# A change to a kernel

A Trainium2 kernel in Tile for eight cores. Each change is traced through the code before it is run; then its result is given, and at the end why.

## The inputs

From the reference program:

~~~python
kernel_name = 'mk_adaln_ffn_d1_seqx_r4_ca6032'
~~~

The reference program's inputs, by name, type and shape, before any split over the cores:

~~~text
x: bfloat16 [8, 512, 256]
cond_256: bfloat16 [8, 64]
L0_cond_q_right: bfloat16 [4, 64]
L0_cond_spectral_gate: bfloat16 [1, 1, 1, 64]
L0_ffn_W_in: bfloat16 [256, 256]
L0_ffn_b_in: bfloat16 [256]
L0_ffn_W_gate: bfloat16 [256, 8]
L0_ffn_b_gate: bfloat16 [8]
L0_ffn_W1: bfloat16 [8, 256, 1024]
L0_ffn_b1: bfloat16 [8, 1024]
L0_ffn_W2: bfloat16 [8, 1024, 256]
L0_ffn_b2: bfloat16 [8, 256]
L0_ffn_W_out: bfloat16 [256, 256]
L0_ffn_b_out: bfloat16 [256]
~~~

## The kernel

This version passes the check below.

~~~python
import concourse.bass as bass
import concourse.tile as tile
from concourse import mybir
from concourse.kernels.custom_comms.operand import DstId, remote_transfer
from concourse.libnrt import PhysicalAddress, get_dma_mask_from_physical, logical_to_physical_core_id
BF = mybir.dt.bfloat16
F16 = mybir.dt.float16
F32 = mybir.dt.float32
I32 = mybir.dt.int32
ALU = mybir.AluOpType
ACT = mybir.ActivationFunctionType
AX = mybir.AxisListType
NG = 8
CAP = 512
PIECES = [(0, 0, 64), (0, 64, 128), (1, 0, 128), (2, 0, 128), (3, 0, 128)]
NROT = 4
LSEL = [(0, 0, 5, 4, 1), (1, 4, 10, 2, 1), (1, 1, 10, 2, -1), (2, 7, 1, 2, 1), (2, 2, 11, 2, -1), (3, 9, 3, 2, 1), (3, 3, 3, 2, -1)]
RSEL = [(0, 0, 5, 4, 1), (1, 1, 13, 2, 1), (1, 4, 7, 2, -1), (2, 2, 5, 2, 1), (2, 8, 5, 2, -1), (3, 3, 6, 2, 1), (3, 6, 6, 2, -1)]
def input_shard_spec():
    return {"x": (("core_a", "core_b", "hbm"), None, None)}
def kernel(tc, ins, outs):
    nc = tc.nc
    out = outs[0]
    ins = {k: v[:] for k, v in ins.items()}
    x = ins["x"]
    V, S, G, PE, SP = nc.vector, nc.scalar, nc.gpsimd, nc.tensor, nc.sync
    with (
        tc.sbuf_pool(name="const", bufs=1) as cp,
    ):
        with tc.manual_schedule():
            r13 = cp.tile([13, 64], BF, name="r13")
            x_sb = cp.tile([128, 4, 256], BF, name="x_sb")
            win = cp.tile([128, 2, 256], BF, name="win")
            wgate = cp.tile([128, 2, 8], BF, name="wgate")
            rows = cp.tile([1, 264], BF, name="rows")
            bout = cp.tile([1, 256], BF, name="bout")
            b1 = cp.tile([8, 1024], BF, name="b1")
            b2 = cp.tile([8, 256], BF, name="b2")
            wout = cp.tile([128, 2, 256], BF, name="wout")
            half = cp.tile([128, 2], F32, name="half")
            V.memset(half[:], -0.5)
            warm = cp.tile([128, 1], F32, name="warm")
            SP.dma_start(out=r13[0:8], in_=ins["cond_256"])
            S.dma_start(out=r13[8:12], in_=ins["L0_cond_q_right"])
            SP.dma_start(out=win[:], in_=ins["L0_ffn_W_in"].rearrange("(k p) c -> p k c", p=128))
            S.dma_start(out=r13[12:13], in_=ins["L0_cond_spectral_gate"].rearrange("a b c d -> (a b c) d"))
            SP.dma_start(out=x_sb[:], in_=x[0].rearrange("(i p) d -> p i d", p=128))
            S.activation(warm[:], half[:, 0:1], ACT.Exp)
            S.dma_start(out=wgate[:], in_=ins["L0_ffn_W_gate"].rearrange("(k p) c -> p k c", p=128))
            SP.dma_start(out=rows[:, 0:256], in_=ins["L0_ffn_b_in"].unsqueeze(0))
            SP.dma_start(out=rows[:, 256:264], in_=ins["L0_ffn_b_gate"].unsqueeze(0))
            SP.dma_start(out=b1[:], in_=ins["L0_ffn_b1"])
            S.dma_start(out=b2[:], in_=ins["L0_ffn_b2"])
            S.dma_start(out=bout[:], in_=ins["L0_ffn_b_out"].unsqueeze(0))
            every = [cp.tile([128, 7, 256], BF, name=f"every{i}") for i in range(4)]
            yo = [cp.tile([128, 256], BF, name=f"yo{i}") for i in range(4)]
            xb = cp.tile([128, 4, 256], F32, name="xb")
            W1 = cp.tile([128, 8 * 2048], BF, name="w1")
            W2 = cp.tile([128, 8 * 2048], BF, name="w2")
            ident = cp.tile([128, 128], BF, name="ident")
            V.memset(ident[:], 0.0)
            G.affine_select(out=ident[:], in_=ident[:], pattern=[[-1, 128]], compare_op=ALU.not_equal, fill=1.0, base=0, channel_multiplier=1)
            ones = cp.tile([128, 128], BF, name="ones")
            V.memset(ones[:], 1.0)
            sm = cp.tile([13, 45], BF, name="sm")
            V.memset(sm[:], 0.0)
            for base, row0, table in ((16, 8, RSEL), (0, 0, LSEL)):
                for k, st, step, n, sign in table:
                    v = sm[:, base + st : base + st + step * (n - 1) + 1 : step]
                    V.tensor_scalar_mul(v, ident[0:13, row0 + k : row0 + k + 1].to_broadcast([13, n]), float(sign))
            V.tensor_copy(sm[:, 33:45], ident[0:13, 0:12])
            V.tensor_copy(sm[:, 32:33], ident[0:13, 12:13])
            identd = cp.tile([128, 64], BF, name="identd")
            V.tensor_add(identd[:], ident[:, 0:64], ident[:, 64:128])
            tri = cp.tile([128, 128], BF, name="tri")
            G.affine_select(out=tri[:], in_=ones[:], pattern=[[1, 128]], compare_op=ALU.is_gt, fill=0.0, base=0, channel_multiplier=-1)
            rc = cp.tile([128, 4, 152], BF, name="rc")
            ra = rc[:, :, 0:24].rearrange("p i (e c) -> p i e c", c=3)
            G.memset(rc[:, :, 24:], 0.0)
            G.iota(ra[:, :, :, 0], pattern=[[128, 4], [0, 8]], base=0, channel_multiplier=0, allow_small_or_imprecise_dtypes=True)
            G.iota(ra[:, :, :, 1], pattern=[[0, 4], [0, 8]], base=0, channel_multiplier=1, allow_small_or_imprecise_dtypes=True)
            id2 = cp.tile([3, 2], BF, name="id2")
            V.tensor_add(id2[:, 0:1], ident[0:3, 0:1], ident[0:3, 1:2])
            V.tensor_copy(id2[:, 1:2], ident[0:3, 2:3])
            t_sb = cp.tile([128, 4, 256], BF, name="t_sb")
            bias = cp.tile([128, 336], F32, name="bias")
            bcol = bias[:, 0:80].rearrange("p (t e) -> p t e", e=8)
            rr = [cp.tile([3, CAP], BF, name=f"rr{q}") for q in range(4)]
            for q in range(4):
                V.memset(rr[q][:], 0.0)
            weff = cp.tile([128, 2, 256], BF, name="weff")
            with tc.psum_pool(name="ps", bufs=1) as pp:
                def ps(shape, dt, tag):
                    return pp.tile(shape, dt, name=tag, tag=tag)
                def warm_up(tag, n):
                    to = ps([128, 512], F32, tag)
                    for _ in range(n):
                        PE.matmul(to[:], lhsT=ones[:], rhs=ones[:].unsqueeze(1).to_broadcast([128, 4, 128]), start=True, stop=True)
                warm_up("c1", 6)
                pq = ps([128, 61], F32, "b0")
                for h in range(2):
                    o = pq[64 * h : 64 * h + 64]
                    PE.matmul(o[:, 0:8], lhsT=r13[:], rhs=sm[:, 16:32].rearrange("p (k j h) -> p h k j", h=2, j=2)[:, h], start=True, stop=True)
                    PE.matmul(o[:, 8:24], lhsT=r13[:], rhs=sm[:, 0:16], start=True, stop=True)
                    PE.matmul(o[:, 24:37], lhsT=r13[:], rhs=sm[:, 32:45], start=True, stop=True)
                    PE.matmul(o[:, 37:45], lhsT=r13[:], rhs=sm[:, 0:16].rearrange("p (k h j) -> p h k j", h=2, j=4)[:, h], start=True, stop=True)
                    PE.matmul(o[:, 45:61], lhsT=r13[:], rhs=sm[:, 16:32], start=True, stop=True)
                cf = cp.tile([128, 61], F32, name="cf")
                V.tensor_copy(cf[:], pq[:])
                sq = cp.tile([128, 12], F32, name="sq")
                ss = cp.tile([128, 2], F32, name="ss")
                V.tensor_mul(sq[:], cf[:, 25:37], cf[:, 25:37])
                prod = cp.tile([128, 2, 2, 4, 4], F32, name="prod")
                V.tensor_mul(
                    prod[:, 0],
                    cf[:, 8:24].rearrange("p (i k) -> p i k", k=4).unsqueeze(1).to_broadcast([128, 2, 4, 4]),
                    cf[:, 0:8].rearrange("p (k j) -> p j k", j=2).unsqueeze(2).to_broadcast([128, 2, 4, 4]),
                )
                V.reduce_sum(ss[:, 0:1], sq[:, 0:8], axis=AX.X)
                V.reduce_sum(ss[:, 1:2], sq[:, 8:12], axis=AX.X)
                V.tensor_mul(
                    prod[:, 1],
                    cf[:, 37:45].rearrange("p (i k) -> p i k", k=4).unsqueeze(2).to_broadcast([128, 2, 4, 4]),
                    cf[:, 45:61].rearrange("p (k j) -> p j k", j=4).unsqueeze(1).to_broadcast([128, 2, 4, 4]),
                )
                V.tensor_scalar_add(ss[:], ss[:], 1e-8)
                rs = cp.tile([128, 2], F32, name="rs")
                G.tensor_tensor(out=rs[:], in0=ss[:], in1=half[:], op=ALU.pow)
                ios = cp.tile([128, 1024], F16, name="ios")
                G.iota(ios[:], pattern=[[1, 1024]], base=1, channel_multiplier=0, allow_small_or_imprecise_dtypes=True)
                G.dma_start(out=wout[:], in_=ins["L0_ffn_W_out"].rearrange("(k p) c -> p k c", p=128))
                iot = cp.tile([128, 512], F16, name="iot")
                G.iota(iot[:], pattern=[[1, 512]], base=0, channel_multiplier=0, allow_small_or_imprecise_dtypes=True)
                ee = [cp.tile([128, 2, CAP], BF, name=f"ee{q}") for q in range(2)]
                for q in range(2):
                    G.memset(ee[q][:], 0.0)
                A = cp.tile([128, 16], F32, name="A")
                V.reduce_sum(A[:], prod[:].rearrange("p a b c k -> p (a b c) k"), axis=AX.X)
                winT = cp.tile([128, 2, 256], BF, name="winT")
                pt = ps([128, 512], BF, "b1")
                for c in range(2):
                    for k in range(2):
                        PE.transpose(pt[:, 256 * c + 128 * k : 256 * c + 128 * k + 128], win[:, k, 128 * c : 128 * c + 128], ident[:])
                S.copy(winT[:].rearrange("p a b -> p (a b)"), pt[:])
                xT = cp.tile([128, 2, 512], BF, name="xT")
                def transpose_x(k):
                    pt = ps([128, 512], BF, f"a{k}")
                    for i in range(4):
                        PE.transpose(pt[:, 128 * i : 128 * i + 128], x_sb[:, i, 128 * k : 128 * k + 128], ident[:])
                    return pt
                pt2 = [None] * 3
                def start_t(q, tag, n):
                    pt2[q] = ps([128, n, 256], F32, tag)
                    PE.matmul(pt2[q][:], lhsT=ones[0:1, :], rhs=rows[:, 0:256].unsqueeze(1).to_broadcast([1, n, 256]), start=True, stop=False)
                pt = transpose_x(0)
                V.tensor_copy(xT[:, 0, :], pt[:])
                start_t(1, "d1", 1)
                scl = cp.tile([128, 1], F32, name="scl")
                V.scalar_tensor_tensor(out=scl[:], in0=rs[:, 0:1], scalar=rs[:, 1:2], in1=cf[:, 24:25], op0=ALU.mult, op1=ALU.mult)
                AA = cp.tile([128, 16], F32, name="AA")
                V.tensor_scalar_mul(AA[:], A[:], scl[:])
                pg = ps([128, 4, 8], F32, "c0")
                for h in range(2):
                    for j in range(4):
                        for c in range(2):
                            PE.matmul(pg[64 * h : 64 * h + 64, j, :], lhsT=winT[:, c, 64 * j : 64 * j + 64], rhs=wgate[:, c, :], start=(c == 0), stop=(c == 1))
                wg1 = cp.tile([128, 4, 8], F32, name="wg1")
                S.copy(wg1[:], pg[:])
                pt = transpose_x(1)
                S.copy(xT[:, 1, :], pt[:])
                pbi = ps([128, 2, 128], F32, "b1")
                for c in range(2):
                    PE.matmul(pbi[:, c, :], lhsT=rows[:, 128 * c : 128 * c + 128], rhs=ones[0:1, :], start=True, stop=True)
                binc = cp.tile([128, 2, 128], BF, name="binc")
                S.copy(binc[:], pbi[:])
                start_t(0, "a0", 2)
                lg = ps([128, 4, 8], F32, "b0")
                PE.matmul(lg[:], lhsT=ones[0:1, :], rhs=rows[:, 256:264].unsqueeze(1).to_broadcast([1, 4, 8]), start=True, stop=False)
                pd = ps([128, 336], F32, "d0")
                PE.matmul(pd[:, 80:336], lhsT=ones[0:1, :], rhs=bout[:], start=True, stop=True)
                for t in range(10):
                    src = b1[:, 128 * t : 128 * t + 128] if t < 8 else b2[:, 128 * t - 1024 : 128 * t - 896]
                    PE.matmul(pd[:, 8 * t : 8 * t + 8], lhsT=src, rhs=ident[0:8, 0:8], start=True, stop=True)
                warm_up("c1", 3)
                prw = cp.tile([128, 2, 8, 4], F32, name="prw")
                V.tensor_mul(
                    prw[:],
                    AA[:, 0:8].rearrange("p (k j) -> p k j", j=4).unsqueeze(2).to_broadcast([128, 2, 8, 4]),
                    wg1[:].rearrange("p j e -> p e j").unsqueeze(1).to_broadcast([128, 2, 8, 4]),
                )
                wlf = cp.tile([128, 2, 8], F32, name="wlf")
                wl = cp.tile([128, 2, 2, 8], BF, name="wl")
                with nc.allow_low_precision("the second term holds what the first one's rounding leaves"):
                    V.reduce_sum(wl[:, 0], prw[:], axis=AX.X)
                V.reduce_sum(wlf[:], prw[:], axis=AX.X)
                V.tensor_sub(wl[:, 1], wlf[:], wl[:, 0])
                Tb = cp.tile([128, 8, 64], BF, name="Tb")
                for n in range(8):
                    if n in (1, 4, 7):
                        S.mul(Tb[:, n, :], identd[:], AA[:, 8 + n : 9 + n])
                    else:
                        V.tensor_scalar_mul(Tb[:, n, :], identd[:], AA[:, 8 + n : 9 + n])
                S.copy(bias[:], pd[:])
                Tbv = Tb[:].rearrange("p (k j) d -> p k (j d)", k=2)
                for i in range(4):
                    for k in range(2):
                        for q in range(2):
                            PE.matmul(lg[:, i, :], lhsT=xT[:, k, 128 * i : 128 * i + 128], rhs=wl[:, q, k, :], start=False, stop=False)
                for c in range(2):
                    PE.matmul(lg[:], lhsT=binc[:, c, :], rhs=wgate[:, c, :].unsqueeze(1).to_broadcast([128, 4, 8]), start=False, stop=(c == 1))
                pw = ps([128, 2, 256], F32, "c0")
                for j in range(2):
                    for k in range(2):
                        PE.matmul(pw[:, j, :], lhsT=Tbv[:, k, 128 * j : 128 * j + 128], rhs=win[:, k, :], start=(k == 0), stop=(k == 1))
                srt = cp.tile([128, 4, 8], F32, name="srt")
                for i in range(4):
                    V.max(out=srt[:, i, :], in_=lg[:, i, :])
                mask = cp.tile([128, 4, 8], BF, name="mask")
                V.tensor_tensor(mask[:], lg[:], srt[:, :, 1:2].to_broadcast([128, 4, 8]), op=ALU.is_ge)
                dl = cp.tile([128, 4, 8], F32, name="dl")
                V.tensor_sub(dl[:], lg[:], srt[:, :, 0:1].to_broadcast([128, 4, 8]))
                ex = cp.tile([128, 4, 8], F32, name="ex")
                S.copy(weff[:], pw[:])
                S.activation(ex[:], dl[:], ACT.Exp)
                G.tensor_mul(ra[:, :, :, 2], ex[:], mask[:])
                se = [cp.tile([128, 4, CAP], BF, name=f"se{q}") for q in range(3)]
                def shapes(eng, counts=None):
                    name = eng.engine.name
                    regs = [eng.alloc_register(f"n{e}_{name}") for e in range(8)]
                    one = eng.alloc_register(f"one_{name}")
                    eng.reg_mov(one, 1)
                    for c in range(0, 8 if counts is None else 32, 8):
                        eng.reg_load(regs, (icnt if counts is None else counts)[0:1, c : c + 8])
                        for q in range(0, 8, 4):
                            to = [eng.shape_register(c + q + e) for e in range(4)]
                            eng.move_shape(to, [[(one, regs[q + e]), (one, one), (one, one), (one, one)] for e in range(4)])
                            yield from to
                def make_s(e, parts=range(4)):
                    for i in parts:
                        ii = V.tensor_scalar(
                            out=se[e % 3][:, i, :].shape_from_register(rd[e]), in0=ios[:, 0:CAP].shape_from_register(rd[e]),
                            scalar1=sl[:, i, e : e + 1], scalar2=None, op0=ALU.is_equal,
                        )
                    return ii
                warm_up("b1", 1)
                pc = ps([128, 4, 8], F32, "c1")
                for i in range(4):
                    PE.matmul(pc[:, i:4, :], lhsT=ones[:], rhs=mask[:, i : i + 1, :].to_broadcast([128, 4 - i, 8]), start=(i == 0), stop=(i == 3))
                sl_ps = ps([128, 4, 8], F32, "b1")
                PE.matmul(sl_ps[:], lhsT=tri[:], rhs=mask[:], start=True, stop=False)
                for j in range(3):
                    PE.matmul(sl_ps[:, j + 1 : 4, :], lhsT=ones[:], rhs=mask[:, j : j + 1, :].to_broadcast([128, 3 - j, 8]), start=False, stop=False)
                PE.matmul(sl_ps[:].rearrange("p i e -> p (i e)"), lhsT=ones[0:1, :], rhs=ones[0:1, 0:32], start=False, stop=True)
                icnt = cp.tile([1, 8], I32, name="icnt")
                V.tensor_scalar_max(icnt[:], pc[0:1, 3, :], 1.0)
                icut = cp.tile([1, 8, 4], I32, name="icut")
                V.tensor_scalar_max(icut[:], pc[0:1].rearrange("p i e -> p e i"), 1.0)
                sl = cp.tile([128, 4, 8], F32, name="sl")
                V.tensor_mul(sl[:], sl_ps[:], mask[:])
                rd_ = shapes(V)
                rd = [next(rd_) for _ in range(4)]
                make_s(0)
                ra_ = list(shapes(S))
                start_t(2, "a1", 1)
                for i in range(4):
                    o = pt2[i // 2 + i // 3][:, i % 2 if i < 2 else 0, :]
                    for k in range(2):
                        PE.matmul(o, lhsT=xT[:, k, 128 * i : 128 * i + 128], rhs=weff[:, k, :], start=False, stop=(i > 0 and k == 1))
                S.copy(t_sb[:, 0:2, :], pt2[0][:])
                V.tensor_copy(t_sb[:, 2, :], pt2[1][:, 0, :])
                S.copy(t_sb[:, 3, :], pt2[2][:, 0, :])
                rd += list(rd_)
                G.tensor_add(xb[:], x_sb[:], bias[:, 80:336].unsqueeze(1).to_broadcast([128, 4, 256]))
                warm_up("c0", 1)
                rp_ = shapes(PE, icut[:].rearrange("p e i -> p (e i)"))
                rp = [next(rp_) for _ in range(8)]
                cnt = cp.tile([128, 8], F32, name="cnt")
                incl = cp.tile([128, 8], F32, name="incl")
                base = cp.tile([128, 8], F32, name="base")
                ibase = cp.tile([1, 8], I32, name="ibase")
                V.tensor_copy(cnt[:], pc[:, 3, :])
                short = cp.tile([1, 8, 8], F32, name="short")
                nshort = cp.tile([1, 8], F32, name="nshort")
                ineed = cp.tile([1, 8], I32, name="ineed")
                den = cp.tile([128, 4], F32, name="den")
        tk = cp.tile([3, 1024 + CAP], BF, name="tk")
        xs = [cp.tile([128, 2, CAP], BF, name=f"xs{q}") for q in range(2)]
        mids = [cp.tile([128, 8, CAP], BF, name=f"mid{q}") for q in range(2)]
        eo = cp.tile([128, 2, 1024 + CAP], BF, name="eo")
        Pm = [cp.tile([128, 512], BF, name=f"P{g}") for g in range(NG)]
        ys = [cp.tile([128, 256], BF, name=f"y{g}") for g in range(NG)]
        tkw = cp.tile([128, NG, 2], F32, name="tkw")
        names = [f"sW{j}" for j in range(16)] + ["sS", "sA", "sD", "sE", "sH", "sF", "sG", "pR", "pE", "sK", "sP", "pC", "sO", "sC"]
        sem = {n: tc.alloc_semaphore(n) for n in names}
        with tc.psum_pool(name="ffn", bufs=1) as fp:
            rot = [fp.tile([128, 512], F32, name=f"rot{q}") for q in range(NROT)]
            pe2 = [[fp.tile([128, 512], F32, name=f"pe{q}{h}") for h in range(2)] for q in range(2)]
            po = [pe2[i // 2][i % 2][:, 0:256] for i in range(4)]
            prog, uses = [], []
            def use(kind, a, t, eng):
                prog.append(("use", len(uses)))
                uses.append((kind, a, t, eng))
            for h in range(2):
                use("X", 0, h, "AD"[h])
            use("R", 0, 0, "D")
            use("X", 1, 0, "A")
            for e in range(8):
                for t in range(8):
                    use("M", e, t, "D" if t % 2 and t + e < 14 else "A")
                    if t == 2 and e < 7:
                        for h in range(2):
                            if e or h:
                                use("X", e + 1, h, "A")
                    if t == 1 and e < 7:
                        use("R", e + 1, 0, "D")
                    k = 8 * e + t
                    if 4 <= k < 63:
                        prog.append(("W", (k - 4) // 8, (k - 4) % 8))
                    if k == 62:
                        prog.append(("W", 7, 3))
                    if k == 53:
                        use("T", 0, 0, "D")
            for t in range(4, 8):
                prog.append(("W", 7, t))
            for g in range(NG):
                if g == 6:
                    prog += [("C", 0, 0), ("C", 0, 1)]
                use("Y", g, 0, "D" if g == 6 else "A")
            prog += [("C", i, g) for i in range(4) for g in range(NG) if i or g > 1]
            nth = {"A": 0, "D": 0}
            order = []
            for kind, a, t, eng in uses:
                nth[eng] += 1
                order.append((eng, nth[eng]))
            at = {u[:3]: i for i, u in enumerate(uses)}
            done = {
                (sem["sO"], 4): [xb, W1, W2, eo, *xs, *mids, *rot, *pe2[0], *pe2[1], *se, tk, *rr, id2, ios, iot, sl, rc, bias, icut, ibase, ineed, den, cnt, base, incl, short, nshort, t_sb, wout, *ys, *Pm, tkw, *ee],
            }
            for i in range(4):
                done.setdefault((sem["sO"], i + 1), []).append(yo[i])
            with tc.tile_critical(name="ffn", done=done):
                for e in range(8):
                    q = slice(2048 * e, 2048 * e + 2048)
                    SP.dma_start(out=W1[:, q].rearrange("p (k c) -> p k c", k=2), in_=ins["L0_ffn_W1"][e].rearrange("(k p) c -> p k c", p=128)).then_inc(sem[f"sW{2 * e}"], 16)
                    SP.dma_start(out=W2[:, q].rearrange("p (k c) -> p k c", k=8), in_=ins["L0_ffn_W2"][e].rearrange("(k p) c -> p k c", p=128)).then_inc(sem[f"sW{2 * e + 1}"], 16)
                def evac(eng, u, r):
                    kind, a, t, _ = uses[u]
                    inc = sem["sA" if eng is S else "sD"]
                    b = rot[u % NROT]
                    if kind == "X" and eng is V:
                        ii = V.tensor_copy(xs[a % 2][:, t, :].shape_from_register(r), b[:].shape_from_register(r))
                    elif kind == "X":
                        ii = eng.activation(xs[a % 2][:, t, :].shape_from_register(r), b[:].shape_from_register(r), ACT.Copy)
                    elif kind == "M":
                        o, i_ = mids[a % 2][:, t, :].shape_from_register(r), b[:].shape_from_register(r)
                        if eng is S:
                            ii = eng.activation(o, i_, ACT.Relu, bias=bcol[:, t, a : a + 1])
                        else:
                            ii = eng.tensor_scalar(out=o, in0=i_, scalar1=bcol[:, t, a : a + 1], scalar2=0.0, op0=ALU.add, op1=ALU.max)
                    elif kind == "T":
                        ii = eng.tensor_copy(tkw[:], b[:, 0 : 2 * NG].rearrange("p (g c) -> p g c", c=2))
                    elif kind == "R":
                        if a >= 4:
                            eng.wait_ge(sem["sK"], a - 3)
                        ii = eng.tensor_copy(rr[a % 4][:].shape_from_register(r), b[0:3].shape_from_register(r))
                    else:
                        ii = (eng.copy if eng is S else eng.tensor_copy)(ys[a][:], b[:, 0:256])
                    ii._wait_ge(sem["pR"], u + 1)
                    ii.then_inc(inc, 1)
                def evac_e(eng, e, h):
                    dst, src = ee[e % 2][:, h, :].shape_from_register(ra_[e] if eng is S else rd[e]), pe2[e % 2][h][:].shape_from_register(ra_[e] if eng is S else rd[e])
                    if e >= 2 and h == 0:
                        eng.wait_ge(sem["sG"], e - 1)
                    if eng is S:
                        ii = S.activation(dst, src, ACT.Identity, bias=bcol[:, 8 + h, e : e + 1])
                    else:
                        eng.wait_ge(sem["sG"], 6)
                        ii = V.tensor_scalar(out=dst, in0=src, scalar1=bcol[:, 8 + h, e : e + 1], scalar2=None, op0=ALU.add)
                    ii._wait_ge(sem["pE"], e + 1)
                    return ii
                def make_p(g):
                    return V.tensor_scalar(out=Pm[g][:], in0=iot[:], scalar1=tkw[:, g, 0:1], scalar2=tkw[:, g, 1:2], op0=ALU.is_equal, op1=ALU.mult)
                G.wait_ge(sem["sC"], 3)
                _, first = nc.values_load_multi_w_load_instructions(ibase[0:1, :], engines=[mybir.EngineType.Pool], min_val=0, max_val=1024)
                def place(e):
                    G.wait_ge(sem["sD"], order[at[("R", e, 0)]][1])
                    if e:
                        G.wait_ge(sem["sK"], e)
                    G.tensor_copy(tk[:, bass.ds(first[e], CAP)], rr[e % 4][:]).then_inc(sem["sK"], 1)
                for e in range(2):
                    place(e)
                for e in range(7):
                    if e < 6:
                        place(e + 2)
                    if e:
                        G.wait_ge(sem["sG"], e)
                    if e == 6:
                        G.wait_ge(sem["sH"], 1)
                        G.tensor_copy(eo[:, 0, bass.ds(first[e], CAP)], ee[0][:, 0, :]).then_inc(sem["sH"], 1)
                        G.wait_ge(sem["sH"], 2)
                        G.tensor_copy(eo[:, 1, bass.ds(first[e], CAP)], ee[0][:, 1, :])._wait_ge(sem["sE"], e + 1).then_inc(sem["sG"], 1)
                        break
                    G.wait_ge(sem["sE"], e + 1)
                    G.tensor_copy(eo[:, :, bass.ds(first[e], CAP)], ee[e % 2][:]).then_inc(sem["sG"], 1)
                def mine(letter, e):
                    return [u for u, (kind, a, t, eng) in enumerate(uses) if eng == letter and at_expert[u] == e]
                at_expert, cur = {}, -1
                for step in prog:
                    if step[0] == "use":
                        kind, a, t, eng = uses[step[1]]
                        if kind == "M":
                            cur = a
                        if kind == "Y":
                            cur = 8
                        at_expert[step[1]] = cur
                for u in mine("A", -1):
                    evac(S, u, ra_[uses[u][1]])
                for e in range(8):
                    us = mine("A", e)
                    for n, u in enumerate(us):
                        evac(S, u, ra_[uses[u][1]])
                        kind, t = uses[u][0], uses[u][2]
                        if e and (kind, t) == ("M", 4):
                            ii = evac_e(S, e - 1, 0)
                            if e == 7:
                                ii.then_inc(sem["sH"], 1)
                        if e and (kind, t) == ("M", 6):
                            evac_e(S, e - 1, 1).then_inc(sem["sE"], 1)
                evac_e(S, 7, 0).then_inc(sem["sF"], 1)
                for u in mine("A", 8):
                    evac(S, u, None)
                chain = [
                    lambda: V.tensor_tensor_scan(out=incl[:], data0=cnt[:], data1=cnt[:], initial=0.0, op0=ALU.add, op1=ALU.bypass),
                    lambda: V.tensor_sub(base[:], incl[:], cnt[:]),
                    lambda: V.tensor_scalar_min(ibase[:], base[0:1, :], 1024.0),
                    lambda: V.reduce_sum(den[:], ra[:, :, :, 2], axis=AX.X),
                    lambda: V.reciprocal(den[:], den[:]),
                    lambda: V.tensor_tensor(short[:], incl[0:1, :].unsqueeze(1).to_broadcast([1, 8, 8]), ios[0:1, 127:1024:128].unsqueeze(2).to_broadcast([1, 8, 8]), op=ALU.is_lt),
                    lambda: V.reduce_sum(nshort[:], short[:], axis=AX.X),
                    lambda: V.tensor_scalar(out=ineed[:], in0=nshort[:], scalar1=7.0, scalar2=1.0, op0=ALU.min, op1=ALU.add),
                ]
                def link(n):
                    ii = chain[n]()
                    if n:
                        ii._wait_ge(sem["sC"], n)
                    ii.then_inc(sem["sC"], 1)
                def part(e, parts):
                    if e and parts[0] == 0:
                        V.wait_ge(sem["pR"], at[("R", e - 1, 0)] + 1)
                    ii = make_s(e + 2, parts)
                    if parts[-1] == 3:
                        ii.then_inc(sem["sS"], 1)
                extra = {}
                def put(e, t, *work):
                    extra.setdefault(("M", e, t), []).append(work)
                for n in range(3):
                    extra.setdefault(("R", 0, 0), []).append((link, n))
                for n in range(3, len(chain)):
                    put((n - 3) // 3, 2 * ((n - 3) % 3) + 1, link, n)
                for e in range(6):
                    put(e, 1, part, e, [0])
                    put(e, 3, part, e, [1])
                    put(e, 5, part, e, [2, 3])
                def p(g):
                    V.wait_ge(sem["sD"], order[at[("T", 0, 0)]][1])
                    make_p(g).then_inc(sem["sP"], 1)
                for g, (e, t) in enumerate([(6, 5), (6, 7), (6, 7), (7, 1), (7, 3), (7, 5), (7, 5)]):
                    extra.setdefault(("T", 0, 0) if t + e == 11 else ("M", e, t), []).append((p, g))
                make_s(1).then_inc(sem["sS"], 1)
                for u in mine("D", -1):
                    evac(V, u, rd[uses[u][1]])
                    for f, *args in extra.pop(uses[u][:3], ()):
                        f(*args)
                for e in range(8):
                    for u in mine("D", e):
                        evac(V, u, rd[uses[u][1]])
                        for f, *args in extra.pop(uses[u][:3], ()):
                            f(*args)
                assert not extra
                last = V.value_load(ibase[0:1, 7:8], min_val=0, max_val=1024)
                evac_e(V, 7, 1).then_inc(sem["sF"], 1)
                V.wait_ge(sem["sG"], 7)
                V.tensor_copy(eo[:, :, bass.ds(last, CAP)], ee[1][:])._wait_ge(sem["sF"], 2).then_inc(sem["sG"], 1)
                p(7)
                for u in mine("D", 8):
                    evac(V, u, None)
                for i in range(4):
                    V.scalar_tensor_tensor(out=yo[i][:], in0=po[i], scalar=den[:, i : i + 1], in1=xb[:, i, :], op0=ALU.mult, op1=ALU.add)._wait_ge(sem["pC"], i + 1).then_inc(sem["sO"], 1)
                seen = {}
                waits = []
                def need(name, n):
                    if seen.get(name, 0) < n:
                        seen[name] = n
                        waits.append((name, n))
                def evacuated(u):
                    need("sA" if order[u][0] == "A" else "sD", order[u][1])
                def mm(*args, **kw):
                    for name, n in waits[:-1]:
                        PE.wait_ge(sem[name], n)
                    ii = PE.matmul(*args, **kw)
                    if waits:
                        ii._wait_ge(sem[waits[-1][0]], waits[-1][1])
                    waits.clear()
                    return ii
                rn = [PE.alloc_register(f"need{g}") for g in range(NG)]
                for step in prog:
                    if step[0] == "use":
                        u = step[1]
                        kind, a, t, eng = uses[u]
                        b = rot[u % NROT]
                        if u >= NROT:
                            evacuated(u - NROT)
                        if kind == "X":
                            need("sS", a)
                            for i in reversed(range(4)):
                                r = rp[4 * a + i]
                                ii = mm(b[:].shape_from_register(r), lhsT=t_sb[:, i, 128 * t : 128 * t + 128], rhs=se[a % 3][:, i, :].shape_from_register(r), start=(i == 3), stop=(i == 0))
                        elif kind == "M":
                            if t == 0 and a % 2 and a < 7:
                                rp += [next(rp_) for _ in range(8)]
                            if t == 0 and a == 6:
                                PE.wait_ge(sem["sC"], len(chain))
                                PE.reg_load(rn, ineed[0:1, :])
                            if t == 0:
                                need(f"sW{2 * a}", 16)
                                evacuated(at[("X", a, 0)])
                                evacuated(at[("X", a, 1)])
                            for k in range(2):
                                c = 2048 * a + 1024 * k + 128 * t
                                ii = mm(b[:].shape_from_register(rp[4 * a + 3]), lhsT=W1[:, c : c + 128], rhs=xs[a % 2][:, k, :].shape_from_register(rp[4 * a + 3]), start=(k == 0), stop=(k == 1))
                        elif kind == "T":
                            need("sK", 8)
                            for g in range(NG):
                                ii = mm(b[:, 2 * g : 2 * g + 2], lhsT=tk[:, 128 * g : 128 * g + 128], rhs=id2[:], start=True, stop=True)
                        elif kind == "R":
                            need("sS", a)
                            for i in reversed(range(4)):
                                r = rp[4 * a + i]
                                ii = mm(b[:].shape_from_register(r), lhsT=rc[:, i, 3 * a : 3 * a + 128], rhs=se[a % 3][:, i, :].shape_from_register(r), start=(i == 3), stop=(i == 0))
                        else:
                            PE.wait_ge(sem["sG"], rn[a])
                            for h in range(2):
                                ii = mm(b[:, 0:256], lhsT=eo[:, h, 128 * a : 128 * a + 128], rhs=wout[:, h, :], start=(h == 0), stop=(h == 1))
                        ii.then_inc(sem["pR"], 1)
                    elif step[0] == "W":
                        _, e, t = step
                        if t == 0:
                            need(f"sW{2 * e + 1}", 16)
                            if e >= 2:
                                need("sE", e - 1)
                        evacuated(at[("M", e, t)])
                        for h in range(2):
                            c = 2048 * e + 256 * t + 128 * h
                            ii = mm(pe2[e % 2][h][:].shape_from_register(rp[4 * e + 3]), lhsT=W2[:, c : c + 128], rhs=mids[e % 2][:, t, :].shape_from_register(rp[4 * e + 3]), start=(t == 0), stop=(t == 7))
                        if t == 7:
                            ii.then_inc(sem["pE"], 1)
                    else:
                        _, i, g = step
                        need("sE", 7)
                        if i > 1:
                            need("sF", 2)
                        need("sP", g + 1)
                        evacuated(at[("Y", g, 0)])
                        ii = mm(po[i], lhsT=Pm[g][:, 128 * i : 128 * i + 128], rhs=ys[g][:], start=(g == 0), stop=(g == NG - 1))
                        if g == NG - 1:
                            ii.then_inc(sem["pC"], 1)
        with tc.collective(replica_groups=[list(range(8))], shared_outs=[e[:] for e in every], sems=len(PIECES)) as cc:
            for arm in tc.SwitchCoreId([mybir.EngineType.Pool, mybir.EngineType.SP, mybir.EngineType.Activation], n=512):
                here = int(arm) % 128
                rank = arm.logical % 8
                cores = [logical_to_physical_core_id(arm.logical - rank + r, arm.node_id_4, trn_type="TRN2") for r in range(8)]
                to = PhysicalAddress.from_phys(cores[0])
                if rank:
                    for sem_, (i, p0, p1) in zip(cc.sems, PIECES):
                        cc.remote_dma_fused([remote_transfer(
                            dst_ids=[DstId(rid=to.rid, pnc=to.pnc)],
                            dma_engine_mask=get_dma_mask_from_physical(here, cores[0]),
                            remote_sem=sem_.sem,
                            src=yo[i][p0:p1],
                            dst=every[i][p0:p1, rank - 1, :],
                        )])
                else:
                    cc.wait_entry_barrier(synchronizes=[every[3][:]])
                    n = sum(get_dma_mask_from_physical(c, here).bit_count() for c in cores[1:])
                    for sem_, (i, p0, p1) in zip(cc.sems, PIECES):
                        if p0 == 0:
                            S.dma_start(out=out[0, 128 * i : 128 * i + 128], in_=yo[i][:])
                        cc.wait_inc(sem_, n, acquire=[every[i][p0:p1]])
                        SP.dma_start(out=out[1:8, 128 * i + p0 : 128 * i + p1].rearrange("r p d -> p r d"), in_=every[i][p0:p1])
~~~

## The check

Each version is built for the chip and then run in the instruction-level simulator with its race detector on. The run must end, and the outputs must be finite and agree with the reference within bounds. A version can fail by a data race, a semaphore race, a deadlock, NaN or inf, wrong values, a read of memory that it has not written, or a refusal by the build. The simulator fills memory that was never written with NaN and refuses most reads of bytes that still belong to an earlier tile. Tile gives a tile its slot at its first write; tiles of one tag take their slots in the order in which the code first writes them, while other ready work may be reordered; a deadlock over slots is found when the kernel is built.

## Change 1, to the kernel above

~~~diff
--- before.py
+++ after.py
@@ -87,7 +87,7 @@
             bcol = bias[:, 0:80].rearrange("p (t e) -> p t e", e=8)
             rr = [cp.tile([3, CAP], BF, name=f"rr{q}") for q in range(4)]
             for q in range(4):
-                V.memset(rr[q][:], 0.0)
+                G.memset(rr[q][:], 0.0)
             weff = cp.tile([128, 2, 256], BF, name="weff")
             with tc.psum_pool(name="ps", bufs=1) as pp:
                 def ps(shape, dt, tag):
@@ -123,9 +123,8 @@
                     cf[:, 37:45].rearrange("p (i k) -> p i k", k=4).unsqueeze(2).to_broadcast([128, 2, 4, 4]),
                     cf[:, 45:61].rearrange("p (k j) -> p j k", j=4).unsqueeze(1).to_broadcast([128, 2, 4, 4]),
                 )
-                V.tensor_scalar_add(ss[:], ss[:], 1e-8)
                 rs = cp.tile([128, 2], F32, name="rs")
-                G.tensor_tensor(out=rs[:], in0=ss[:], in1=half[:], op=ALU.pow)
+                G.tensor_scalar(out=rs[:], in0=ss[:], scalar1=1e-8, scalar2=-0.5, op0=ALU.add, op1=ALU.pow)
                 ios = cp.tile([128, 1024], F16, name="ios")
                 G.iota(ios[:], pattern=[[1, 1024]], base=1, channel_multiplier=0, allow_small_or_imprecise_dtypes=True)
                 G.dma_start(out=wout[:], in_=ins["L0_ffn_W_out"].rearrange("(k p) c -> p k c", p=128))
@@ -220,7 +219,8 @@
                 dl = cp.tile([128, 4, 8], F32, name="dl")
                 V.tensor_sub(dl[:], lg[:], srt[:, :, 0:1].to_broadcast([128, 4, 8]))
                 ex = cp.tile([128, 4, 8], F32, name="ex")
-                S.copy(weff[:], pw[:])
+                for j in range(2):
+                    S.copy(weff[:, j, :], pw[:, j, :])
                 S.activation(ex[:], dl[:], ACT.Exp)
                 G.tensor_mul(ra[:, :, :, 2], ex[:], mask[:])
                 se = [cp.tile([128, 4, CAP], BF, name=f"se{q}") for q in range(3)]
@@ -262,12 +262,12 @@
                 make_s(0)
                 ra_ = list(shapes(S))
                 start_t(2, "a1", 1)
-                for i in range(4):
-                    o = pt2[i // 2 + i // 3][:, i % 2 if i < 2 else 0, :]
-                    for k in range(2):
+                for k in range(2):
+                    for i in range(4):
+                        o = pt2[i // 2 + i // 3][:, i % 2 if i < 2 else 0, :]
                         PE.matmul(o, lhsT=xT[:, k, 128 * i : 128 * i + 128], rhs=weff[:, k, :], start=False, stop=(i > 0 and k == 1))
                 S.copy(t_sb[:, 0:2, :], pt2[0][:])
-                V.tensor_copy(t_sb[:, 2, :], pt2[1][:, 0, :])
+                S.copy(t_sb[:, 2, :], pt2[1][:, 0, :])
                 S.copy(t_sb[:, 3, :], pt2[2][:, 0, :])
                 rd += list(rd_)
                 G.tensor_add(xb[:], x_sb[:], bias[:, 80:336].unsqueeze(1).to_broadcast([128, 4, 256]))
~~~

### Trace

1. Hunks in order.
 - Hunk 1: the four memsets of `rr[q]` ([3, 512] bf16, SBUF) move from `V` to `G`.
 - Hunk 2: `V.tensor_scalar_add(ss…, 1e-8)` goes. `G.tensor_tensor(… half …, pow)` becomes one `G.tensor_scalar` with `add 1e-8` then `pow -0.5`, from `ss` to `rs`.
 - Hunk 3: one `S.copy(weff, pw)` becomes two, over j = 0 and 1 (256 columns each; `pw` is in tag `c0`).
 - Hunk 4: the loops over i and k are exchanged for the matmuls into `pt2[0..2]` (tags `a0`, `d1`, `a1`), and the copy of `t_sb[:, 2]` moves from `V` to `S`.

 No semaphore, tag or shape changes.

2. Hunk 1, legality. `rr[q]` lies in `cp`, an SBUF pool, so the rule that GpSimd has no PSUM access is not touched. A bf16 memset on three partitions starting at 0 needs no PSUM and no special dtype; `G.memset(ee[q][:], 0.0)` is another bf16 Pool memset in this code.

3. Hunk 1, order. The next writer of `rr` is `evac` kind "R": `ii = eng.tensor_copy(rr[a % 4][:].shape_from_register(r), …)` on `V`, in the critical section. Before the diff both writers were on one engine; now the first is Pool. Can V's copy for a = 0 meet a Pool memset still running?
 - `rr` is listed among the tiles of the critical section's `done`, and Tile tracks write-after-write dependencies across engines.
 - There is also a chain in the data. The copy waits `pR >= u + 1`, set by a PE matmul that reads `rc`. The last Pool write to `rc` is `G.tensor_mul(ra[:, :, :, 2], ex[:], mask[:])`, far behind the memsets on the Pool queue.
 - `rr` and `rc[0:3]` on partitions 0 to 2 belong to the same core 0, and a core takes instructions one after another.

 Both routes give the order for a = 0; later experts use slots 1, 2, 3 and then reuse, guarded by `sK`.

4. Hunk 1, readers. `place(e)` runs `G.tensor_copy(tk[…], rr[e % 4][:])` over all 512 columns, after `sD` reaches the count of R. Columns past the expert's count come from the memset. All four slots are still cleared once, with the same value, so no NaN reaches `tk`.

5. Hunk 2, values. Before: ss + 1e-8 was stored, then raised to half = -0.5. After: the same sum and power in one instruction. `ss` has shape [128, 2], as has `rs`; column 0 sums 8 squares and column 1 four, so each base is at least 1e-8 and the power is finite. `ss` is now left without the addend; does another line read it? A search of the printed code finds only the two `reduce_sum` writes and this read. The result agrees up to rounding.

6. Hunk 2, legality and order. The operands are fp32 in SBUF and the scalars are immediates. `ALU.pow` already runs on Pool in the form with two tensors. The Trainium skill does not say which ALU operations Pool's `tensor_scalar` takes, so a small doubt stays; no printed line refuses it. The producers are `V.reduce_sum(ss[:, 0:1]…)` and `ss[:, 1:2]`; Tile makes Pool wait for both. The reader is `scl`, which takes `rs[:, 0:1]` and `rs[:, 1:2]` on V. `half` loses one reader, but `S.activation(warm[:], half[:, 0:1], ACT.Exp)` still reads a written tile.

7. Hunk 3, PSUM. `pw` is [128, 2, 256] fp32: 2048 bytes, one bank. The matmuls run j = 0 (k = 0 start, k = 1 stop), then j = 1 likewise. Might `S.copy(weff[:, 0, :], pw[:, 0, :])` read the bank while PE writes the j = 1 half? The Trainium skill's PSUM page makes that a collision even at disjoint columns. Both copies stand in the code after all four matmuls, and Tile serializes two engines within one bank of a tensor, so the j = 0 copy also follows the j = 1 matmuls. The start of j = 1 clears the bank's bits, not its data, and the j = 0 group was already complete.

8. Hunk 3, coverage. j = 0 fills `weff[:, 0, :]` and j = 1 fills `weff[:, 1, :]`; together they cover the former tile. The next tile of tag `c0` is `warm_up("c0", 1)`, whose first write must await the release of `pw`, now after two S reads. S needs nothing from that tile to do those copies, so no cycle arises.

9. Hunk 4, trips. The index `i // 2 + i // 3` gives 0, 0, 1, 2 for i = 0..3, with inner index 0, 1, 0, 0. Old order: (i,k) = (0,0), (0,1), (1,0) … New: (0,0), (1,0), (2,0), (3,0), (0,1), … (3,1). Each output still gets k = 0 and k = 1 exactly once on top of the bias matmul.

10. Hunk 4, accumulation bits. Is any group cleared in the middle? `start_t(0, "a0", 2)` sets all 512 columns of its bank with one `start=True`; `start_t(1, "d1", 1)` and `start_t(2, "a1", 1)` each own another bank. Every matmul of the loop has `start=False`, so none clears. Interleaving across three banks therefore adds everywhere. Between `start_t(1)` and the loop no other tile takes tag `d1`; `a1`'s `transpose_x(1)` tile was read into `xT[:, 1]` earlier.

11. Hunk 4, stop flags. In bank `a0` the k = 1 trips go i = 0 with stop False, then i = 1 with stop True, so the last write of the bank carries the stop. For i = 2 and 3, stop falls at k = 1, their last trip. Nothing reads between; `S.copy(t_sb[:, 0:2, :], pt2[0][:])` comes after the whole loop.

12. Hunk 4, operands. k = 0 reads `weff[:, 0, :]` and `xT[:, 0]`; k = 1 reads `weff[:, 1, :]` and `xT[:, 1]`, all written earlier by V or S. PE may start k = 0 after the first copy of hunk 3, and the second half has its own writer ahead of the k = 1 reads.

13. The moved copy. `S.copy(t_sb[:, 2, :], pt2[1][:, 0, :])` reads PSUM fp32 and writes SBUF bf16, as its neighbours do. Its wait is on PE's matmuls only. S's next instructions are `t_sb[:, 3]` and then the critical section; V's `rd += list(rd_)` needs `icnt`, not `t_sb`. The reader of `t_sb` is PE in kind "X", behind the dependencies of the section, which already had to cover S writes to this tile.

14. Weighing. Every moved write keeps its bytes, and the accumulation order stays inside the banks' rules. The riskiest new access is the Pool memset of `rr` before V's write; Tile's tracking closes it, and the read of `rc` before `pR` orders it again. The one open point is Pool `tensor_scalar` with `pow`. The forecast is a pass.

Verdict before the run: it passes the check (chance of passing: 87 in 100).

### Result

The version was refused by the build.

~~~text
AssertionError: tensor_scalar on nc.gpsimd: op0=add and op1=pow must each be one of bypass, add, subtract, mult, max, min, is_equal, is_gt, is_ge, is_le, is_lt, the Pool engine's TENSOR_SCALAR op set (neuron-cc: NCC_IXCG966 "Instruction engine check failed (Pool)"; a bit-vector op pair is a Vector-engine-only form there, NCC_IBIR766). not_equal and the bit-vector ops run on nc.vector.tensor_scalar; divide, pow, mod and abs_max on neither engine's tensor_scalar
~~~

## Trying a fix

Step 6 found the place and left it as its doubt: whether Pool's `tensor_scalar` takes `pow`. The message settles it: `op0=add` is in Pool's op set, `op1=pow` is not, and `pow` runs on neither engine's `tensor_scalar`. A repair has to restore `add` on V and, if it keeps `pow`, the two-tensor `pow` on Pool.

~~~diff
--- before.py
+++ after.py
@@ -125,5 +125,6 @@
                 )
                 rs = cp.tile([128, 2], F32, name="rs")
-                G.tensor_scalar(out=rs[:], in0=ss[:], scalar1=1e-8, scalar2=-0.5, op0=ALU.add, op1=ALU.pow)
+                V.tensor_scalar_add(ss[:], ss[:], 1e-8)
+                G.tensor_tensor(out=rs[:], in0=ss[:], in1=half[:], op=ALU.pow)
                 ios = cp.tile([128, 1024], F16, name="ios")
                 G.iota(ios[:], pattern=[[1, 1024]], base=1, channel_multiplier=0, allow_small_or_imprecise_dtypes=True)
~~~

The two restored instructions are the ones of the passing kernel, and both sit after the sums into `ss`, so the refusal goes and `rs` has its former values. The other hunks stay: Pool clears `rr`, the `weff` copy is split, the matmul loops are exchanged and S copies `t_sb[:, 2]`. The build stopped before any of these was run, so a second fault there could still show; the tracked dependencies and untouched accumulation bits make it unlikely. Chance of passing: 90 in 100.

The patched version passed the check.

The run confirms that restoring the two-instruction form clears the refusal and that the other three hunks pass together; none was tested alone, and the patched version was not run on a chip. The patch cures the fault and gives up all of hunk 2, the fold into one instruction. "A repair has to restore `add` on V" is too strong: `add` is in Pool's set, so a Pool `tensor_scalar` would be allowed the addend alone. The printed code shows no second place to mend.

## Why change 1 failed

The set of operations belongs to the instruction form, here TENSOR_SCALAR on Pool, and the build's own message is its source. `pow` fails it on either engine, so moving the folded instruction to V would not help.

Before the change the power was a `G.tensor_tensor`, with its exponent read from the tile that `V.memset(half[:], -0.5)` filled, and the addend was a V instruction of its own; neither asked a `tensor_scalar` for `pow`.

On a chip. The build refuses this version, so no program exists and nothing reaches a chip.

The trace in hindsight. Step 6 went wrong. It reached the right instruction and asked which operations Pool's `tensor_scalar` takes, then kept only "a small doubt", since "no printed line refuses it" and since `ALU.pow` "already runs on Pool in the form with two tensors". That carries an operation over from one instruction to another.

The printed code gave a hint, not proof: the original spends a separate V instruction on the addend and a [128, 2] tile of -0.5 on the exponent. That is an odd detour if one `tensor_scalar` could do both. Knowing the allowed set was needed to settle it.

Step 4 says that columns past the expert's count come from the memset. That fails for experts 4 to 7: they reuse the slots through `rr[a % 4]`, and each copy writes only its own count of columns, so columns past it can hold the rows of the expert four before. Those are finite values, so the step's conclusion that no NaN reaches `tk` still holds. Step 14 named the open point and still forecast a pass. The refusal tested none of the other hunks' steps; the patched version keeps those hunks and passed, which agrees with the forecast for them taken together.

To carry over. When two elementwise instructions are folded into one `tensor_scalar`, check `op0` and `op1` against that instruction's own set on its engine; `pow` passing in Pool's `tensor_tensor` says nothing about `tensor_scalar`.
